# A change to a kernel

A Trainium2 kernel in raw Bass. Each change is traced through the code before it is run; then its result is given, and at the end why.

## The inputs

From the reference program:

~~~python
kernel_name = 'mk_adj_resnorm_d4_adj_r2_f97d93'
~~~

The reference program's inputs, by name, type and shape:

~~~text
x: float32 [64, 128, 64]
adj: float32 [64, 128, 128]
nodemask: bool [64, 128]
L0_gnn_W_pre: float32 [128, 64]
L0_gnn_b_pre: float32 [64]
L0_gnn_W_post: float32 [832, 64]
L0_gnn_b_post: float32 [64]
L1_gnn_weight: float32 [64, 64]
L1_gnn_bias: float32 [64]
L2_gnn_W1: float32 [64, 128]
L2_gnn_b1: float32 [128]
L2_gnn_W2: float32 [128, 64]
L2_gnn_b2: float32 [64]
~~~

## The kernel

This version passes the check below. Parts that the changes do not touch are left out, as marked.

~~~python
from contextlib import ExitStack
import numpy as np
import concourse.bass as bass
from concourse import mybir
ALU = mybir.AluOpType
ACT = mybir.ActivationFunctionType
AX = mybir.AxisListType
F32 = mybir.dt.float32
BF16 = mybir.dt.bfloat16
I32 = mybir.dt.int32
U8 = mybir.dt.uint8
B, N, D, H = 64, 128, 64, 128
G = 8
NG = B // G
PAIRS = G // 2
C = G * D
LN_EPS = 1e-5
PNA_EPS = 1e-5
AVG_D_LOG = 4.86
DILATE_ABOVE = 10.0
TAUS = (0.25, 0.5, 0.75)
QUANTILE_WEIGHTS = (0.25, 0.5, 0.25)
NEG_BIG = 1.0e9
EMPTY = 2.0 ** 30
# ... lines 25 to 27 left out
MEMBER = 128.0
CAP0 = (128, 128, 128, 128, 96, 72, 48, 32, 16, 16, 16, 16, 16)
CAP2 = (128, 128, 128, 128, 96, 72, 48, 32, 16, 16, 16)
K0, K2 = len(CAP0), len(CAP2)
OFF0 = [sum(CAP0[:k]) for k in range(K0)]
# ... lines 33 to 35 left out
KR0 = (K0 + 1) * G
STEPS2 = K2 + 2
RANKS = int(np.ceil(max(TAUS) * (K2 - 1))) + 1
INV, RATIO, AMP, ATT, RDEN, MASK, RDEN1 = range(7)
NF = 7
ROWW = 3 * NF + 1
# ... lines 42 to 64 left out
    for number, layer in enumerate(layers):
        for a, b, _, high in layer:
# ... lines 67 to 71 left out
        for a, b, _, high in layer:
# ... lines 73 to 85 left out
ORDER = """
# ... lines 87 to 95 left out
    g2:0@0 e2:0@0 g2:1@0 e2:1@0 g2:2@0 e2:2@0 g2:3@0 e2:3@0
    c2@-1 c2e@-1 c3@-1 z2@-1 n2q@-1 n2d@-1 n2r@-1 n2x@-1 xr@-1 c6@-1 z3@-1 n3q@-1 n3d@-1 n3r@-1 n3x@-1 sc@-1
    lc@2 lr@2 lx@1
# ... lines 99 to 108 stand in the diff
        def sb(name, shape, dt=F32):
            return ctx.enter_context(nc.sbuf_tensor(name, shape, dt))
        def sem(name):
            return ctx.enter_context(nc.semaphore(name))
        PG = [ctx.enter_context(nc.psum_tensor(f"ring{k}", [128, 512], F32)) for k in range(2)]
        PT = ctx.enter_context(nc.psum_tensor("relab", [128, 1024], F32))
        PQ = ctx.enter_context(nc.psum_tensor("pna", [128, 1024], F32))
        PZ = ctx.enter_context(nc.psum_tensor("rest", [128, 1024], F32))
# ... lines 117 to 119 left out
        full128 = sb("full128", [128, 128], BF16)
        onesb = sb("onesb", [128, 512], BF16)
        row0 = sb("row0", [128, 128], BF16)
        row0e = sb("row0e", [128, 128], BF16)
        nege = sb("nege", [128, D], BF16)
        tie = sb("tie", [128, 512], BF16)
        tie8 = sb("tie8", [128, G], BF16)
        place = sb("place", [128, N])
        thr = sb("thr", [128, K0 + 1, G])
        rows3 = sb("rows3", [128, 128], BF16)
        rowsel = sb("rowsel", [KR0, G, 128], BF16)
        pcol = sb("pcol", [KR0, W0], BF16)
        cap0 = sb("cap0", [KR0, 1])
        colsel = sb("colsel", [128, 2, 32], BF16)
        step_at = sb("step_at", [32, 1])
# ... lines 135 to 141 stand in the diff
        not_member = sb("not_member", [128, 1])
        base = sb("base", [128, B])
        weights = sb("weights", [128, wpack.shape[1]])
        bdx = sb("bdx", [128, 2, 3 * D])
        bdw = sb("bdw", [128, 2, D])
# ... lines 147 to 153 stand in the diff
        mask8 = sb("mask8", [128, B], U8)
        maskb = sb("maskb", [128, B], BF16)
        deg = sb("deg", [128, B])
        rows = sb("rows", [128, NF, B])
        rowlo = sb("rowlo", [128, NF, B])
        rowsb = sb("rowsb", [128, B, ROWW], BF16)
        rtmp = sb("rtmp", [128, 2, B])
        raw = weights[:, 0:9 * D].rearrange("p (k d) -> p k d", k=9)
        bdqp = weights[:, 9 * D:9 * D + 256]
        wat = weights[:, 9 * D + 256:9 * D + 384]
# ... lines 164 to 173 left out
        P = sb("P", [128, G, N])
# ... lines 175 to 179 left out
        nkS = sb("nkS", [KR0, NG])
# ... lines 181 to 192 left out
        ovs = sb("ovs", [32, PAIRS, N])
        hot = sb("hot", [128, G, W0], BF16)
        emp = sb("emp", [KR0, W0], BF16)
# ... lines 196 to 205 left out
        rp = sb("rp", [128, G, D])
        wv = sb("wv", [128, G, D])
        m4 = sb("m4", [128, G, 2, D])
        ys = sb("ys", [128, G // 2, 2, D])
        yy = sb("yy", [128, G // 2, D])
# ... lines 211 to 222 left out
        xr = sb("xr", [128, G, D])
        xo = sb("xo", [128, G, D])
        excess = sb("excess", [128, 4])
# ... lines 226 to 244 left out
        made = sem("made")
        logs_in, logs, rows_in, rows_ok = (sem(n) for n in ("logs_in", "logs", "rows_in", "rows_ok"))
        wdve, vps, wok = sem("wdve"), sem("vps"), sem("wok")
# ... lines 248 to 258 left out
        def before(eng, name, t, back=1, per=1, k=None):
            if t.fast and t.n >= back:
                eng.wait_ge(s[name], (t.n - back) * per + (per if k is None else k))
        def flat(ap):
            return ap.rearrange("p g d -> p (g d)")
        def bank(ps, k):
            return ps[:, k * 512:(k + 1) * 512]
        def parse(order):
            parsed = []
            for entry in order.split():
                name, lag = entry.split("@")
# ... lines 270 to 284 stand in the diff
                for j in range(2 if kind != "w" else 1):
                    at = 2 * k + j if kind != "w" else k
# ... lines 287 to 289 left out
        noted = dict(g0=count_fill("g0", 2 * G, "slot0"), g2=count_fill("g2", 2 * PAIRS, "slot2"),
                     wr=count_fill("w", RANKS, "weighed"))
# ... lines 292 to 304 left out
        CHUNK = 16
# ... lines 306 to 308 left out
        FIRST, OTHERS = slice(0, CHUNK), slice(CHUNK, B)
        def sync_fast(sp):
            part = sync_steps(sp)
# ... lines 312 to 324 left out
            sp.wait_ge(stored, 16 * B)
        def tensor_steps(pe):
# ... lines 327 to 333 left out
            def kc(t):
                pe.wait_ge(s["cm"], given(t))
                before(pe, "sgnT", t)
                new(PT[:, 0:G], identb[:, :], tie8[:, :])
                for g in range(G):
                    last = add(PT[:, g:g + 1], Cm[:, g, :], full128[:, 0:1])
# ... lines 340 to 345 stand in the diff
                last.then_inc(s["kb_ps"], 1)
            def yr(t):
                pe.wait_ge(s["P"], given(t))
# ... lines 349 to 352 left out
            def ap(t):
                pe.wait_ge(s["ysb"], given(t))
                for g in range(G):
                    last = new(cols(PT, g), P[:, g, :], Ysb[:, g, :])
                last.then_inc(s["ap_ps"], 1)
            def sm(t, b=0):
# ... lines 359 to 364 stand in the diff
                else:
                    pe.wait_ge(s["gt"], given(t))
# ... lines 367 to 379 left out
            def p1(t):
# ... lines 381 to 390 left out
            def va(t):
# ... lines 392 to 397 left out
                            add(PT[:, g * N + 32 * b:g * N + 32 * b + 32], Pb[:, g, :], dts[:, b, g, :])
                            last = add(PT[32 * b:32 * b + 32, g * N:(g + 1) * N], dts[:, b, g, :], Pb[:, g, :])
# ... lines 400 to 405 stand in the diff
                for a in range(2):
                    last = mm(PT[0:32, 0:512], colsel[:, a, :], validT[:, a:G:2, :], start=a == 0, stop=a == 1)
# ... lines 408 to 411 left out
            def xt(t):
                pe.wait_ge(s["P"], given(t))
                pe.wait_ge(xn_in, 16 * given(t))
                before(pe, "zf", t, 1, 2)
                for g in range(G):
                    a, c = g % 2, g // 2
                    last = new(PQ[64 * a:64 * a + 64, c * N:(c + 1) * N], xn[:, g, :], P[:, g, :])
# ... lines 419 to 424 stand in the diff
                        last = add(cols(PQ, c, 256), xT[:, c, :], bdqp)
                last.then_inc(s["qp_ps"], 1)
            def ss(t):
# ... lines 428 to 432 left out
            def mt(t):
# ... lines 434 to 438 left out
                last.then_inc(s["mT_ps"], 1)
            def g0(t, g):
# ... lines 441 to 446 stand in the diff
                        pe.wait_ge(s[last[0]], last[1])
                    new(PG[which][:, 0:hi - lo], rowsel[:, g, :], emp[:, lo:hi])
                    pe.wait_ge(s["hot0"], given(t, K0, slots_in))
# ... lines 450 to 453 left out
            def yl(t, h):
                pe.wait_ge(s["mTs"], given(t))
                pe.wait_ge(s["mx"], given(t))
                if h:
                    pe.wait_ge(s["zf"], given(t, 2, h))
# ... lines 459 to 466 left out
            def b1(t):
# ... lines 468 to 474 left out
            def b2(t):
# ... lines 476 to 480 left out
            def b3(t):
# ... lines 482 to 485 left out
            def g2(t, c):
                if c == 0:
                    pe.wait_ge(s["parts2"], given(t))
                for j, (lo, hi, slots_in) in enumerate(((0, SPLIT2, 3), (SPLIT2, W2, K2))):
# ... lines 490 to 494 left out
                    pe.wait_ge(s["hot2"], given(t, K2, slots_in))
                    for a in range(2):
                        add(ps[64 * a:64 * a + 64, 0:hi - lo], nege[:, :], hot[:, 2 * c + a, lo:hi])
                    for part in range(3):
                        for a in range(2):
                            done = add(ps[64 * a:64 * a + 64, 0:hi - lo], parts2[:, 2 * c + a, part, :],
                                       hot[:, 2 * c + a, lo:hi])
# ... lines 502 to 507 stand in the diff
                new(PG[which][:, 0:PAIRS * CAP2[r]], delta[:, r, :, :].rearrange("p a d -> p (a d)"),
                    sgnT[t.n % KEEP][:, :, 0:CAP2[r]]).then_inc(s["w_ps"], 1)
            def c2(t):
                ahead = min(t.n + 1, NG - 1) if t.fast else t.n
                pe.wait_ge(s["xT2"], ahead + 1)
                pe.wait_ge(s["z1"], ahead + 1)
# ... lines 514 to 517 left out
            def c3(t):
# ... lines 519 to 523 left out
            def c6(t):
# ... lines 525 to 528 left out
            def general0(t):
                pe.wait_ge(s["parts0"], given(t))
                with pe.Fori(0, N) as m:
                    pe.wait_ge(s["pick"], t.g * (2 * N) + m + 1)
                    for h in range(2):
                        new(PG[h][:, :], row0e[:, :], onesb[:, :])
                        for g in range(4 * h, 4 * h + 4):
                            at, src = cols(PG[h], g % 4), hot[:, g, 0:N]
# ... lines 537 to 561 left out
            return dict(kc=kc, kb=kb, yr=yr, ap=ap, sm=sm, p1=p1, dt=dt, va=va, p2=p2, cr=cr, xt=xt, qp=qp, ss=ss, mt=mt,
                        g0=g0, yl=yl, b1=b1, b2=b2, b3=b3, g2=g2, wr=wr, c2=c2, c3=c3, c6=c6,
# ... lines 564 to 574 stand in the diff
            A = nc.scalar.activation
            def rank(t):
# ... lines 577 to 583 left out
                last.then_inc(s["rank"], 1)
            def ysb(t):
                act.wait_ge(s["y_ps"], given(t))
                act.wait_ge(s["cm"], given(t))
                A(flat(Ysb[:, :, :]), PT[:, :], ACT.Copy).then_inc(s["ysb"], 1)
            def adj(t):
                act.wait_ge(s["ap_ps"], given(t))
                before(act, "z3_ps", t, KEEP)
                A(flat(adjP[t.n % KEEP][:, :, :]), PT[:, :], ACT.Copy).then_inc(s["adjP"], 1)
            def kn(t, b=0):
# ... lines 594 to 596 left out
                A(keyN[:, :, :], PT[:, 512:772].rearrange("p (k n) -> p k n", k=2)[:, :, 0:N], ACT.Relu,
                  bias=not_member[:, 0:1]).then_inc(s["keyN"], 1)
                A(dcol[:, :, :], PT[:, 640:770 + 130].rearrange("p (k n) -> p k n", k=2)[:, :, 0:2],
                  ACT.Copy).then_inc(s["dcol"], 1)
            def k1(t):
# ... lines 602 to 604 left out
            def dtc(t, b=0):
# ... lines 606 to 692 left out
            def n2q(t):
                before(act, "rd3", t)
                square(t, sqB, zB, ("z2", given(t)), "sq2")
            def n2r(t):
                root(t, stB, "rd2", "sd2")
            def n3q(t):
                square(t, sqB, zB, ("z3", given(t)), "sq3")
            def n3r(t):
                root(t, stB, "rd3", "sd3")
            def b1e(t):
                act.wait_ge(s["ax_ps"], given(t))
                before(act, "z1_ps", t)
                A(flat(AxT[:, :, :]), PZ[:, 0:512], ACT.Copy).then_inc(s["AxT"], 1)
            def b3e(t):
                act.wait_ge(s["xT2_ps"], given(t))
                before(act, "hT_ps", t, 2)
                A(flat(x2T[t.n % 2][:, :, :]), PZ[:, 0:512], ACT.Copy).then_inc(s["xT2"], 1)
            def xh(t):
                act.wait_ge(s["x2"], given(t))
                before(act, "g2_ps", t, 1, 2 * PAIRS)
                A(parts2[:, :, 0, :], x2[t.n % 2][:, :, :], ACT.Copy).then_inc(s["xh"], 1)
            def c2e(t):
# ... lines 715 to 718 left out
            return dict(rank=rank, ysb=ysb, adj=adj, kn=kn, k1=k1, dtc=dtc, vt=vt, k2=k2, sg=sg, xs=xs, qo=qo, ac=ac,
                        sd=sd, mts=mts, e0=e0, e2=e2, n0q=n0q, n0r=n0r, n1q=n1q, n1r=n1r, n2q=n2q, n2r=n2r, n3q=n3q,
                        n3r=n3r, b1e=b1e, b3e=b3e, xh=xh, c2e=c2e)
        def scalar_fast(act):
            part = scalar_steps(act)
# ... lines 724 to 732 stand in the diff
            def own(ins):
                count[0] += 1
# ... lines 735 to 770 stand in the diff
                V.memset(biasb[:, :, :], 0.0)
                V.memset(bdx[:, :, :], 0.0)
# ... lines 773 to 824 stand in the diff
                at = [rowsb[:, graphs, k * NF:(k + 1) * NF] for k in range(3)]
                src, low = (x[:, :, graphs].rearrange("p f b -> p b f") for x in (rows, rowlo))
                own(V.tensor_copy(at[0], src))
                own(V.tensor_tensor(low, src, at[0], ALU.subtract))
                own(V.tensor_copy(at[1], low))
                own(V.tensor_tensor(low, low, at[1], ALU.subtract))
                own(V.tensor_copy(at[2], low))
                pool.sem_inc(rows_ok, 1)
# ... lines 833 to 839 left out
            def pb(t):
                pool.wait_ge(s["P"], given(t))
                before(pool, "va_ps", t)
                V.tensor_copy(flat(Pb[:, :, :]), flat(P[:, :, :])).then_inc(s["Pb"], 1)
            def se(t):
                pool.wait_ge(s["p1_ps"], given(t))
                V.affine_select(out=selfT[:, :, :], in_=maskP[:, :, :], compare_op=ALU.not_equal, fill=1.0, base=0,
                                pattern=[[0, G], [-1, N]], channel_multiplier=1).then_inc(s["selfT"], 1)
            def sk(t, b=0):
# ... lines 849 to 873 left out
            def we(t):
# ... lines 875 to 878 left out
                V.tensor_tensor(wv[:, :, :], wv[:, :, :], QQ[:, :, 1, :], ALU.add).then_inc(s["we"], 1)
            def yy_(t, h):
                pool.wait_ge(s["ys"], given(t, 2, h + 1))
                if t.n or h:
                    pool.wait_ge(s["zf"], given(t, 2, h))
                V.tensor_tensor(yy[:, :, :], ys[:, :, 0, :], ys[:, :, 1, :], ALU.add).then_inc(s["yy"], 1)
            def p2p(t):
                pool.wait_ge(s["xh"], given(t))
                before(pool, "g2_ps", t, 1, 2 * PAIRS)
                parts(x2[t.n % 2][:, :, :], lambda k: parts2[:, :, k, :]).then_inc(s["parts2"], 1)
            def ov(t):
                pool.wait_ge(s["sgnT"], given(t))
                if t.n:
                    pool.wait_ge(s["ovs"], t.n)
                V.tensor_tensor(flat(ovs[:, :, :]), flat(ovs[:, :, :]), flat(sgnT[t.n % KEEP][:, :, :]),
                                ALU.add).then_inc(s["ovs"], 1)
            def xr_(t):
                pool.wait_ge(s["x3"], given(t))
                before(pool, "z3", t)
                V.tensor_tensor(xr[:, :, :], x3[:, :, :], factor(t, RDEN1), ALU.mult).then_inc(s["xr"], 1)
            def sc(t):
                pool.wait_ge(s["xo"], given(t))
                pool.wait_ge(s["rowP"], given(t))
                for g in range(G):
# ... lines 903 to 916 stand in the diff
            marks = {}
# ... lines 918 to 924 left out
            def own(ins):
                mark("own", ins)
                need("own")
# ... lines 928 to 931 left out
            def degrees(graphs):
                for k in range(graphs.start // CHUNK, graphs.stop // CHUNK):
                    dve.wait_ge(deg_in[k], 16)
                    own(V.tensor_reduce(deg[:, k * CHUNK:(k + 1) * CHUNK], chunk[k], AX.X, ALU.add))
                V.tensor_scalar(rtmp[:, 0, graphs], deg[:, graphs], 1.0, None, ALU.add).then_inc(logs_in, 1)
            def factors(graphs, number):
                dve.wait_ge(logs_in, number)
                own(V.reciprocal(rows[:, RDEN, graphs], rtmp[:, 0, graphs]))
                own(V.tensor_scalar(rows[:, RDEN, graphs], rows[:, RDEN, graphs], FLT_MAX, None, ALU.min))
                V.tensor_scalar(rows[:, RDEN1, graphs], rows[:, RDEN, graphs], 1.0, None, ALU.add)
                own(V.tensor_scalar(rows[:, RATIO, graphs], deg[:, graphs], 1.0, None, ALU.max))
                own(V.reciprocal(rows[:, INV, graphs], rows[:, RATIO, graphs]))
                own(V.tensor_tensor(rows[:, RATIO, graphs], deg[:, graphs], rows[:, INV, graphs], ALU.mult))
                dve.wait_ge(logs, number)
                own(V.tensor_scalar(rows[:, AMP, graphs], rtmp[:, 1, graphs], 1.0 / AVG_D_LOG, None, ALU.mult))
                own(V.tensor_scalar(rtmp[:, 0, graphs], rtmp[:, 1, graphs], PNA_EPS, None, ALU.max))
# ... lines 948 to 953 stand in the diff
                degrees(FIRST)
                factors(FIRST, 1)
# ... lines 956 to 962 stand in the diff
                own(V.tensor_scalar(rawmean[:, :], rawmean[:, :], 1.0 / D, None, ALU.mult))
                V.tensor_tensor(raw[:, :, :], raw[:, :, :], per_row(rawmean[:, :]), ALU.subtract).then_inc(wdve, 1)
                dve.wait_ge(wdve, 1)
# ... lines 966 to 973 left out
                for k in range(3):
                    own(V.tensor_copy(biasp[:, :, :], biasr[:, :, :]))
                    at = slice(32 * k, 32 * k + 1)
# ... lines 977 to 982 left out
                    for j in (2, 3):
                        V.tensor_copy(biasb[at, j, :].rearrange("p (g d) -> p g d", g=G),
# ... lines 985 to 998 stand in the diff
                at = tmp[0:32, 128:134].rearrange("p (h k) -> p h k", h=2)
                for k in range(3):
# ... lines 1001 to 1007 stand in the diff
                own(V.tensor_tensor(z[:, :, :, :], z[:, :, :, :], z1[:, :, :, :], ALU.max))
                own(V.tensor_scalar(z[:, :, :, :], z[:, :, :, :], -1.0, 1.0, ALU.mult, ALU.add))
# ... lines 1010 to 1021 left out
                dve.sem_inc(wok, 1)
            def cm_(t):
                dve.wait_ge(c_in, 16 * given(t))
                before(dve, "kb_ps", t)
                V.tensor_scalar(flat(Cm[:, :, :]), flat(Cc[:, :, :]), 0.0, None, ALU.is_gt).then_inc(s["cm"], 1)
            def kcn(t):
                dve.wait_ge(s["kc_ps"], given(t))
# ... lines 1029 to 1039 stand in the diff
                V.tensor_tensor(P[:, :, :], place[:, :].unsqueeze(1).broadcast_to([128, G, N]),
                                per_row(ssum[:, :], N), ALU.is_equal).then_inc(s["P"], 1)
            def nb(t, b=0):
                dve.wait_ge(s["ysb"], given(t))
                if t.dil(b) > 1:
                    dve.wait_ge(s["sm_ps"], t.dil(b) - 1)
                at = slice(32 * b, 32 * b + 32)
                V.scalar_tensor_tensor(out=nbY[:, :, :], in0=P[:, :, at], scalar=HUGE, in1=Ysb[:, :, at],
                                       op0=ALU.mult, op1=ALU.is_lt).then_inc(s["nbY"], 1)
            def mp(t):
                dve.wait_ge(s["adjP"], given(t))
                before(dve, "va_ps", t)
                V.tensor_scalar(flat(maskP[:, :, :]), flat(adjP[t.n % KEEP][:, :, :]), 0.0, None,
                                ALU.is_gt).then_inc(s["maskP"], 1)
            def rw(t):
# ... lines 1055 to 1064 left out
            def dr(t, b=0):
# ... lines 1066 to 1073 left out
                for blk in range(2):
                    last = V.scalar_tensor_tensor(out=drop[:, blk, :], in0=keyN[:, blk, :], scalar=skp[:, 5, blk:blk + 1],
                                                  in1=drop[:, blk, :], op0=ALU.is_equal, op1=ALU.add)
                last.then_inc(s["drop"], 1)
# ... lines 1078 to 1084 stand in the diff
                before(dve, "g2_ps", t, 1, 2 * PAIRS)
                for k in range(lo, hi):
                    V.tensor_scalar(hot[:, :, OFF0[k]:OFF0[k] + CAP0[k]], key1[:, :, 0:CAP0[k]], k + 1.0, None,
                                    ALU.is_equal).then_inc(s["hot0"], 1)
            def h2(t, lo, hi):
                dve.wait_ge(s["key2"], given(t))
                dve.wait_ge(s["g0_ps"], given(t, 2 * G))
                for k in range(lo, hi):
                    V.tensor_scalar(hot[:, :, OFF2[k]:OFF2[k] + CAP2[k]], key2[t.n % 2][:, :, 0:CAP2[k]], k + 1.0, None,
                                    ALU.is_equal).then_inc(s["hot2"], 1)
            def ng(t):
                dve.wait_ge(s["qh"], given(t))
                dve.wait_ge(s["parts0p"], given(t))
                V.tensor_scalar(parts0[:, :, :, 1, :].rearrange("p g k d -> p (g k) d"),
                                parts0[:, :, :, 0, :].rearrange("p g k d -> p (g k) d"), -1.0, None,
                                ALU.mult).then_inc(s["parts0"], 1)
            def me(t):
                dve.wait_ge(s["acs"], given(t))
                dve.wait_ge(s["rp"], given(t))
                before(dve, "mT_ps", t)
                V.tensor_tensor(m4[:, :, 0, :], rp[:, :, :], QQ[:, :, 0, :], ALU.add).then_inc(s["mean"], 1)
            def va2(t):
                dve.wait_ge(s["we"], given(t))
# ... lines 1108 to 1110 left out
            def tr(t):
                dve.wait_ge(s["slot0"], given(t, 2 * G))
                def at(k, n, c=None):
# ... lines 1114 to 1121 left out
                mark("wide", V.scalar_tensor_tensor(out=mxT, in0=at(0, 128), scalar=-NEG_BIG, in1=at(1, 128),
                                                    op0=ALU.max, op1=ALU.max))
# ... lines 1124 to 1158 left out
                V.tensor_tensor(flat(zF[:, :, :]), PZ[:, 512:1024], flat(x1[:, :, :]), ALU.add).then_inc(s["z1"], 1)
# ... lines 1160 to 1201 left out
            def z2_(t):
# ... lines 1203 to 1207 left out
                V.tensor_tensor(zB[:, :, :], zB[:, :, :], x2[t.n % 2][:, :, :], ALU.add).then_inc(s["z2"], 1)
            def n2d(t):
                summed(t, stB, sqB, "sq2", "rd2")
            def n2x(t):
# ... lines 1212 to 1214 left out
            def z3_(t):
# ... lines 1216 to 1218 left out
                dve.wait_ge(s["xr"], given(t))
                V.tensor_tensor(zB[:, :, :], zB[:, :, :], xr[:, :, :], ALU.add).then_inc(s["z3"], 1)
            def n3d(t):
                summed(t, stB, sqB, "sq3", "rd3")
            def n3x(t):
# ... lines 1224 to 1226 left out
            def restart():
                dve.wait_ge(s["chain_dve"], count[0])
                dve.sem_clear(s["chain_dve"])
                count[0] = 0
                marks.clear()
            def flip_fills():
                own(V.tensor_scalar(row0e[:, :], row0e[:, :], -1.0, None, ALU.mult))
                own(V.tensor_scalar(nege[:, :], nege[:, :], -1.0, None, ALU.mult))
# ... lines 1235 to 1249 stand in the diff
                own(V.tensor_scalar(earlier, earlier, 1.0, None, ALU.is_equal))
                dve.wait_ge(s["yl_ps"], given(t, 2))
# ... lines 1252 to 1254 left out
                for k in range(3):
                    own(V.tensor_scalar(post[:, k, :], cntN, -1.0, TAUS[k], ALU.add, ALU.mult))
                row = PG[0][:, :].rearrange("p (g d) -> p g d", g=G)
# ... lines 1258 to 1265 stand in the diff
                    own(V.tensor_tensor(one, mine, row, ALU.is_lt))
                    own(V.tensor_tensor(two, mine, row, ALU.is_le))
# ... lines 1268 to 1280 left out
                        else:
                            own(V.tensor_tensor(gsum[:, :, :], gsum[:, :, :], one, ALU.add))
# ... lines 1283 to 1289 stand in the diff
                V.tensor_tensor(x2T[t.n % 2][:, :, :], x2T[t.n % 2][:, :, :],
                                PT[:, 0:512].rearrange("p (c n) -> p c n", c=PAIRS), ALU.add).then_inc(s["o2T"], 1)
            def check_counts():
                own(V.tensor_reduce(excess[0:KR0, 2:3], nkS[:, :], AX.X, ALU.max))
                own(V.tensor_tensor(excess[0:KR0, 0:1], excess[0:KR0, 2:3], cap0[:, :], ALU.is_gt))
                dve.wait_ge(s["ovs"], NG)
# ... lines 1296 to 1301 left out
                own(V.tensor_reduce(excess[0:32, 1:2], tmp.rearrange("p c n -> p (c n)"), AX.X, ALU.max))
                V.tensor_tensor(excess[:, 3:4], excess[:, 0:1], excess[:, 1:2], ALU.max).then_inc(over_a, 1)
# ... lines 1304 to 1324 stand in the diff
            block.tensor(tensor_fast)
            block.scalar(scalar_fast)
# ... lines 1327 to 1342 left out
        with nc.If(any_over > 0):
            for n in range(NG, 2 * NG):
                t = Turn(n)
                with nc.Block() as block:
                    @block.sync
                    def _(sp):
                        part = sync_steps(sp)
# ... lines 1350 to 1360 left out
                        pool.sem_clear(s["chain_pool"])
# ... lines 1362 to 1364 left out
                        dve.sem_clear(s["chain_dve"])
# ... lines 1366 to 1373 left out
    x, adj = a["x"], a["adj"]
# ... lines 1375 to 1384 left out
        at = 9 * D
# ... lines 1386 to 1409 left out
~~~

## The check

Each version is built for the chip and then run in the instruction-level simulator with its race detector on. The run must end, and the outputs must be finite and agree with the reference within bounds. A version can fail by a data race, a semaphore race, a deadlock, NaN or inf, wrong values, a read of memory that it has not written, or a refusal by the build. The simulator fills memory that was never written with NaN and refuses most reads of bytes that still belong to an earlier tile.

## Change 1, to the kernel above

~~~diff
--- before.py
+++ after.py
@@ -99,10 +99,10 @@
 """
 def only(names):
     return " ".join(x for x in ORDER.split() if x.partition("@")[0].partition(":")[0] in names.split())
-TENSOR_ORDER = only("kc kb yr ap sm p1 dt va p2 cr xt qp ss mt g0 yl b1 b2 b3 g2 wr c2 c3 c6")
-SCALAR_ORDER = only("rank ysb adj kn k1 dtc vt k2 sg xs qo ac sd mts e0 e2 n0q n0r n1q n1r n2q n2r n3q n3r b1e b3e xh c2e")
-VECTOR_ORDER = only("cm kcn P nb mp rw dr em h0 ng me va2 tr ys zf n0d n0x z1 n1d n1x h2 so wg ag z2 n2d n2x z3 n3d n3x")
-GPSIMD_ORDER = only("pb se sk p0 rp we yy p2p ov xr sc")
+TENSOR_ORDER = "pre:0@1 " + only("kc kb yr ap sm p1 dt va p2 cr xt qp ss mt g0 yl b1 b2 b3 g2 wr c2 c3 c6")
+SCALAR_ORDER = "pre:0@1 pre:1@0 " + only("rank ysb adj kn k1 dtc vt k2 sg xs qo ac sd mts e0 e2 n0q n0r n1q n1r n2q n2r n3q n3r b1e b3e xh c2e")
+VECTOR_ORDER = "pre:0@1 pre:1@1 pre:2@1 pre:3@1 pre:4@0 pre:5@0 " + only("cm kcn P nb mp rw dr em h0 ng me va2 tr ys zf n0d n0x z1 n1d n1x h2 so wg ag z2 n2d n2x z3 n3d n3x")
+GPSIMD_ORDER = "pre:0@1 pre:1@1 pre:2@1 pre:3@0 " + only("pb se sk p0 rp we yy p2p ov xr sc")
 SYNC_ORDER = only("lc lr lx")
 def adj_kernel(nc, x_nat, adj_rows, adj_cols, node_mask, wpack, wrows, out):
     with ExitStack() as ctx:
@@ -135,7 +135,11 @@
         cap2 = sb("cap2", [32, 1])
         steps_of = sb("steps_of", [32, 4])
         parity = sb("parity", [32, 2])
-        rank_no = sb("rank_no", [32, RANKS])
+        rank_no = sb("rank_no", [KR0, N])
+        row_no = sb("row_no", [KR0, 1], I32)
+        row_bits = sb("row_bits", [KR0, 4], I32)
+        row_is = sb("row_is", [KR0, 4])
+        slot_is = sb("slot_is", [KR0, K0])
         sel8 = sb("sel8", [KR0, G])
         delta = sb("delta", [32, RANKS, 2, D], BF16)
         eps = sb("eps", [128, 2])
@@ -147,7 +151,6 @@
         wmm = sb("wmm", [128, 3 * D])
         biasr = sb("biasr", [128, 4, D])
         biasm = sb("biasm", [128, 4])
-        biaso = sb("biaso", [128, 4, D])
         biasp = sb("biasp", [128, 4, D], BF16)
         biasb = sb("biasb", [128, 4, 512], BF16)
         rawmean = sb("rawmean", [128, 9])
@@ -270,15 +273,13 @@
                 name, _, which = name.partition(":")
                 parsed.append((name, [int(k) for k in which.split("-") if k], int(lag)))
             return parsed
-        def pipeline(order, part, between={}):
+        def pipeline(order, part):
             todo = parse(order)
             low, high = min(x[2] for x in todo), max(x[2] for x in todo)
             for number in range(-high, NG - low):
                 for name, which, lag in todo:
                     if 0 <= number + lag < NG:
                         part[name](Turn(number + lag), *which)
-                if number + high in between:
-                    between[number + high]()
         ring, fills = {}, []
         def count_fill(kind, per, ended):
             def note(t, k):
@@ -340,6 +341,7 @@
                 last.then_inc(s["kc_ps"], 1)
             def kb(t):
                 pe.wait_ge(s["kcN"], given(t))
+                pe.wait_ge(made, 2)
                 for h in range(2):
                     new(bank(PT, h), row0[:, :], tie[:, :])
                     last = add(bank(PT, h), full128[:, :], flat(Cm[:, 4 * h:4 * h + 4, :]))
@@ -359,6 +361,7 @@
                 pe.wait_ge(s["Pb"], given(t))
                 pe.wait_ge(s["adjP"], given(t))
                 pe.wait_ge(rows_ok, 1 if t.g < 2 else 2)
+                pe.wait_ge(made, 3)
                 pe.wait_ge(s["nbY"], t.dil(b))
                 if b:
                     pe.wait_ge(s["dts"], t.dil(b - 1))
@@ -400,6 +403,7 @@
                 last.then_inc(s["va_ps"], 1)
             def p2(t):
                 pe.wait_ge(s["validT"], given(t))
+                pe.wait_ge(made, 4)
                 places(validT, "p2_ps")
             def cr(t):
                 pe.wait_ge(s["key2"], given(t))
@@ -419,6 +423,7 @@
                 last.then_inc(s["xT_ps"], 1)
             def qp(t):
                 pe.wait_ge(s["xTs"], given(t))
+                pe.wait_ge(wok, 1)
                 for h in range(2):
                     new(bank(PQ, h), rows3[:, :], biasb[:, 0, :])
                     for c in (2 * h, 2 * h + 1):
@@ -441,6 +446,7 @@
                 if g == 0:
                     pe.wait_ge(s["parts0"], given(t))
                     pe.wait_ge(s["emp"], given(t))
+                    pe.wait_ge(wok, 2)
                 for j, (lo, hi, slots_in) in enumerate(((0, SPLIT0, 4), (SPLIT0, W0, K0))):
                     which, last = ring["g0", t.n, 2 * g + j]
                     if last:
@@ -502,6 +508,7 @@
                     done.then_inc(s["g2_ps"], 1)
             def wr(t, r):
                 pe.wait_ge(s["sgnT"], given(t))
+                pe.wait_ge(wok, 3)
                 which, last = ring["w", t.n, r]
                 if last:
                     pe.wait_ge(s[last[0]], last[1])
@@ -564,11 +571,12 @@
                         general0=general0, general2=general2)
         def tensor_fast(pe):
             part = tensor_steps(pe)
+            def pre(t, k):
+                if t.n == 0:
+                    pe.wait_ge(wdve, 1)
+                    nc.tensor.matmul(PZ[:, 0:3 * D], wat, flat(raw[:, 6:9, :]), start=True, stop=True).then_inc(vps, 1)
             pe.wait_ge(made, 1)
-            pe.wait_ge(wdve, 1)
-            nc.tensor.matmul(PQ[:, 0:3 * D], wat, flat(raw[:, 6:9, :]), start=True, stop=True).then_inc(vps, 1)
-            pe.wait_ge(wok, 1)
-            pipeline(TENSOR_ORDER, part)
+            pipeline(TENSOR_ORDER, dict(part, pre=pre))
             pe.wait_ge(over_a, 1)
             nc.tensor.transpose(PZ[0:1, 0:128], excess[:, 3:4], ident[:, :]).then_inc(over_b, 1)
         def scalar_steps(act):
@@ -724,9 +732,11 @@
             def logarithm(graphs, number):
                 act.wait_ge(logs_in, number)
                 nc.scalar.activation(rtmp[:, 1, graphs], rtmp[:, 0, graphs], ACT.Ln).then_inc(logs, 1)
-            act.wait_ge(made, 1)
-            logarithm(FIRST, 1)
-            pipeline(SCALAR_ORDER, part, {0: lambda: logarithm(OTHERS, 2)})
+            def pre(t, k):
+                if t.n == 0:
+                    logarithm((FIRST, OTHERS)[k], k + 1)
+            act.wait_ge(made, 3)
+            pipeline(SCALAR_ORDER, dict(part, pre=pre))
         def gpsimd_steps(pool):
             V = nc.gpsimd
             count = [0]
@@ -735,36 +745,36 @@
                 ins.then_inc(s["chain_pool"], 1)
                 pool.wait_ge(s["chain_pool"], count[0])
             def constants():
+                own(V.memset(onesb[:, :], 1.0))
+                V.memset(full128[:, :], 128.0)
                 own(V.memset(ident[:, :], 0.0))
                 own(V.affine_select(out=ident[:, :], in_=ident[:, :], compare_op=ALU.not_equal, fill=1.0,
                                     base=0, pattern=[[-1, 128]], channel_multiplier=1))
                 V.tensor_copy(identb[:, :], ident[:, :])
-                own(V.memset(onesb[:, :], 1.0))
-                V.memset(full128[:, :], 128.0)
+                own(V.iota(tie8[:, :], [[0, G]], base=127, channel_multiplier=-1, allow_small_or_imprecise_dtypes=True))
+                pool.sem_inc(made, 1)
+                V.memset(row0[:, :], 0.0)
+                own(V.memset(tie[:, :], 0.0))
+                own(V.memset(row0[0:1, :], 1.0))
+                own(V.iota(tie[0:1, :], [[0, 4], [-1, 128]], base=127, channel_multiplier=0,
+                           allow_small_or_imprecise_dtypes=True))
+                V.iota(place[:, :], [[2, N]], base=-126, channel_multiplier=0, allow_small_or_imprecise_dtypes=True)
+                own(V.iota(thr[:, :, :], [[-128, K0 + 1], [0, G]], base=-128, channel_multiplier=0,
+                           allow_small_or_imprecise_dtypes=True))
+                own(V.tensor_scalar(thr[:, :, :], thr[:, :, :], 0.5, None, ALU.add))
+                pool.sem_inc(made, 1)
+                V.iota(base[:, :], [[N, B]], base=0, channel_multiplier=0, allow_small_or_imprecise_dtypes=True)
+                V.iota(rowsb[:, :, ROWW - 1], [[0, B]], base=0, channel_multiplier=1,
+                       allow_small_or_imprecise_dtypes=True)
                 V.memset(umx[:, 0:1], 1.0)
                 V.memset(umx[:, 129:130], 1.0)
+                V.memset(not_member[:, :], -MEMBER)
+                V.memset(eps[:, 0:1], PNA_EPS)
+                V.memset(eps[:, 1:2], LN_EPS)
                 own(V.affine_select(out=umx[:, 1:129], in_=onesb[:, 0:128], compare_op=ALU.is_ge, fill=0.0,
                                     base=0, pattern=[[1, 128]], channel_multiplier=-1))
                 own(V.affine_select(out=umx[:, 1:129], in_=umx[:, 1:129], compare_op=ALU.not_equal, fill=MEMBER + 1.0,
                                     base=0, pattern=[[-1, 128]], channel_multiplier=1))
-                V.memset(row0[:, :], 0.0)
-                own(V.memset(tie[:, :], 0.0))
-                own(V.memset(row0[0:1, :], 1.0))
-                V.iota(tie[0:1, :], [[0, 4], [-1, 128]], base=127, channel_multiplier=0,
-                       allow_small_or_imprecise_dtypes=True).then_inc(s["chain_pool"], 1)
-                count[0] += 1
-                pool.wait_ge(s["chain_pool"], count[0])
-                V.iota(tie8[:, :], [[0, G]], base=127, channel_multiplier=-1, allow_small_or_imprecise_dtypes=True)
-                V.iota(place[:, :], [[2, N]], base=-126, channel_multiplier=0, allow_small_or_imprecise_dtypes=True)
-                own(V.iota(thr[:, :, :], [[-128, K0 + 1], [0, G]], base=-128, channel_multiplier=0,
-                           allow_small_or_imprecise_dtypes=True))
-                V.tensor_scalar(thr[:, :, :], thr[:, :, :], 0.5, None, ALU.add)
-                V.memset(not_member[:, :], -MEMBER)
-                V.memset(eps[:, 0:1], PNA_EPS)
-                V.memset(eps[:, 1:2], LN_EPS)
-                V.iota(base[:, :], [[N, B]], base=0, channel_multiplier=0, allow_small_or_imprecise_dtypes=True)
-                V.iota(rowsb[:, :, ROWW - 1], [[0, B]], base=0, channel_multiplier=1,
-                       allow_small_or_imprecise_dtypes=True)
                 own(V.memset(rows3[:, :], 0.0))
                 for k in range(3):
                     own(V.memset(rows3[32 * k:32 * k + 1, :], 1.0))
@@ -773,52 +783,16 @@
                 own(V.memset(bdw[:, :, :], 0.0))
                 pool.sem_inc(made, 1)
             def tables():
+                V.iota(row_no[:, :], [[0, 1]], base=0, channel_multiplier=1)
+                V.iota(rank_no[:, :], [[1, N]], base=0, channel_multiplier=0, allow_small_or_imprecise_dtypes=True)
+                V.memset(ovs[:, :, :], 0.0)
+                V.memset(excess[:, :], 0.0)
+                V.memset(nege[:, :], -EMPTY)
                 own(V.memset(row0e[:, :], 0.0))
                 own(V.memset(row0e[0:1, :], EMPTY))
-                V.memset(nege[:, :], -EMPTY)
-                V.memset(ovs[:, :, :], 0.0)
-                V.memset(excess[:, :], 0.0)
                 own(V.memset(colsel[:, :, :], 0.0))
                 for a in range(2):
-                    V.memset(colsel[:, a, a:2 * STEPS2:2], 1.0)
-                V.memset(step_at[:, :], 0.5 - (STEPS2 - 1))
-                V.memset(cap2[:, :], -126.0)
-                V.memset(steps_of[:, 0:1], 0.0)
-                V.memset(steps_of[:, 1:2], 0.0)
-                V.memset(steps_of[:, 2:3], 0.5)
-                V.memset(steps_of[:, 3:4], -0.5)
-                V.memset(parity[:, :], 0.0)
-                V.memset(sel8[:, :], 0.0)
-                own(V.memset(cap0[:, :], 0.0))
-                def stair(tile, k, value, wide):
-                    return V.affine_select(out=tile, in_=tile, compare_op=ALU.is_ge, fill=float(value),
-                                           base=-wide * (k + 1), pattern=[[0, 1]], channel_multiplier=1)
-                for k in range(STEPS2 - 2, -1, -1):
-                    stair(step_at[:, :], k, 0.5 - k, 2)
-                    stair(cap2[:, :], k, 2 * (CAP2[k - 1] if k else N) - 126, 2)
-                    stair(steps_of[:, 0:1], k, k - 1 if k else K2 - 1, 2)
-                    stair(steps_of[:, 1:2], k, k - 2 if k else 0, 2)
-                    stair(steps_of[:, 3:4], k, -0.5 if k > 1 else 0.0, 2)
-                    V.affine_select(out=parity[:, :], in_=parity[:, :], compare_op=ALU.not_equal, fill=1.0,
-                                    base=-2 * k, pattern=[[-1, 2]], channel_multiplier=1)
-                    own(V.iota(rank_no[:, :], [[1, RANKS]], base=0, channel_multiplier=0,
-                               allow_small_or_imprecise_dtypes=True))
-                for k in range(K0 - 1, -1, -1):
-                    stair(cap0[:, :], k, CAP0[k], G)
-                    own(V.affine_select(out=sel8[:, :], in_=sel8[:, :], compare_op=ALU.not_equal, fill=1.0,
-                                        base=-G * k, pattern=[[-1, G]], channel_multiplier=1))
-                V.tensor_copy(rowsel[:, :, :], sel8[:, :].unsqueeze(2).broadcast_to([KR0, G, 128]))
-                def each_slot(do):
-                    for k in range(K0):
-                        last = do(k, pcol[:, OFF0[k]:OFF0[k] + CAP0[k]])
-                    own(last)
-                each_slot(lambda k, at: V.iota(at, [[1, CAP0[k]]], base=0, channel_multiplier=0,
-                                               allow_small_or_imprecise_dtypes=True))
-                each_slot(lambda k, at: V.affine_select(out=at, in_=at, compare_op=ALU.is_ge, fill=-1.0, base=-G * k,
-                                                        pattern=[[0, CAP0[k]]], channel_multiplier=1))
-                each_slot(lambda k, at: V.affine_select(out=at, in_=at, compare_op=ALU.is_ge, fill=-1.0,
-                                                        base=G * k + G - 1, pattern=[[0, CAP0[k]]],
-                                                        channel_multiplier=-1))
+                    own(V.memset(colsel[:, a, a:2 * STEPS2:2], 1.0))
                 pool.sem_inc(made, 1)
             def split_rows(graphs, number):
                 pool.wait_ge(rows_in, number)
@@ -903,14 +877,15 @@
                     nc.gpsimd.indirect_dma_start(
                         out=out, out_offset=bass.IndirectOffsetOnAxis(ap=idx[t.n % ROWKEEP][:, g:g + 1], axis=0),
                         in_=xo[:, g, :], in_offset=None).then_inc(stored, 16)
-            return dict(constants=constants, tables=tables, split_rows=split_rows, pb=pb, se=se, sk=sk, p0=p0, rp=rpd,
+            once = (constants, lambda: split_rows(FIRST, 1), tables, lambda: split_rows(OTHERS, 2))
+            def pre(t, k):
+                if t.n == 0:
+                    once[k]()
+            return dict(pre=pre, pb=pb, se=se, sk=sk, p0=p0, rp=rpd,
                         we=we, yy=yy_, p2p=p2p, ov=ov, xr=xr_, sc=sc)
         def gpsimd_fast(pool):
             part = gpsimd_steps(pool)
-            part["constants"]()
-            part["split_rows"](FIRST, 1)
-            part["tables"]()
-            pipeline(GPSIMD_ORDER, part, {0: lambda: part["split_rows"](OTHERS, 2)})
+            pipeline(GPSIMD_ORDER, part)
         def vector_steps(dve):
             V = nc.vector
             count = [0]
@@ -948,6 +923,7 @@
                 own(V.reciprocal(rtmp[:, 1, graphs], rtmp[:, 0, graphs]))
                 V.tensor_scalar(rows[:, ATT, graphs], rtmp[:, 1, graphs], AVG_D_LOG, None, ALU.mult).then_inc(rows_in, 1)
             def prepare():
+                dve.wait_ge(made, 3)
                 dve.wait_ge(mask_in, 16)
                 V.tensor_copy(maskb[:, :], mask8[:, :])
                 own(V.tensor_copy(rows[:, MASK, :], mask8[:, :]))
@@ -956,7 +932,7 @@
             def weigh_in():
                 dve.wait_ge(w_in, 16)
                 dve.wait_ge(bias_in, 16)
-                dve.wait_ge(made, 1)
+                dve.wait_ge(made, 3)
                 V.tensor_tensor(raw[0:64, 0, :], raw[0:64, 0, :], ident[0:64, 0:64], ALU.add)
                 own(V.tensor_tensor(raw[64:128, 0, :], raw[64:128, 0, :], ident[64:128, 64:128], ALU.add))
                 own(V.tensor_reduce(rawmean[:, :], raw[:, :, :], AX.X, ALU.add))
@@ -985,14 +961,51 @@
                                       biasp[at, j:j + 1, :].broadcast_to([1, G, D]))
                     own(V.tensor_tensor(biasr[:, :, :], biasr[:, :, :], biasp[:, :, :], ALU.subtract))
                 dve.wait_ge(vps, 1)
-                v = PQ[:, 0:3 * D].rearrange("p (f d) -> p f d", f=3)
+                v = PZ[:, 0:3 * D].rearrange("p (f d) -> p f d", f=3)
                 for a in range(2):
                     at = slice(64 * a, 64 * a + 64)
                     V.tensor_tensor(bdx[at, a, 0:D], v[at, 0, :], raw[at, 0, :], ALU.add)
                     own(V.tensor_copy(bdx[at, a, D:3 * D].rearrange("p (f d) -> p f d", f=2), v[at, 1:3, :]))
                 dve.sem_inc(wok, 1)
+            def tables():
+                dve.wait_ge(made, 4)
+                for k, (how, by) in enumerate(((ALU.logical_shift_right, 3), (ALU.bitwise_and, 7),
+                                               (ALU.logical_shift_right, 1), (ALU.bitwise_and, 1))):
+                    last = V.tensor_scalar(row_bits[:, k:k + 1], row_no[:, :], by, None, how)
+                own(last)
+                own(V.tensor_copy(row_is[:, :], row_bits[:, :]))
+                slot, graph = row_is[:, 0:1], row_is[:, 1:2]
+                step, odd = row_is[0:32, 2:3], row_is[0:32, 3:4]
+                V.tensor_scalar(slot_is[:, :], rank_no[:, 0:K0], slot, None, ALU.is_equal)
+                own(V.tensor_scalar(sel8[:, :], rank_no[:, 0:G], graph, None, ALU.is_equal))
+                V.tensor_copy(rowsel[:, :, :], sel8[:, :].unsqueeze(2).broadcast_to([KR0, G, 128]))
+                for k in range(K0):
+                    V.tensor_scalar(pcol[:, OFF0[k]:OFF0[k] + CAP0[k]], rank_no[:, 0:CAP0[k]], 1.0, slot_is[:, k:k + 1],
+                                    ALU.add, ALU.mult)
+                V.tensor_scalar(step_at[:, :], step, -1.0, 0.5, ALU.mult, ALU.add)
+                V.tensor_scalar(parity[:, 0:2], rank_no[0:32, 0:2], odd, None, ALU.is_equal)
+                V.tensor_scalar(steps_of[:, 1:2], step, -2.0, 0.0, ALU.add, ALU.max)
+                V.memset(steps_of[:, 2:3], 0.5)
+                V.tensor_scalar(steps_of[:, 3:4], step, 1.5, -0.5, ALU.is_gt, ALU.mult)
+                V.tensor_scalar(cap0[:, :], slot, 0.0, 128.0, ALU.mult, ALU.add)
+                V.tensor_scalar(cap2[:, :], step, 0.0, 2.0 * 128 - 126, ALU.mult, ALU.add)
+                V.tensor_scalar(steps_of[:, 0:1], step, 0.5, float(K2), ALU.is_lt, ALU.mult)
+                own(V.tensor_scalar(row_is[0:32, 1:2], step, K2 + 0.5, None, ALU.is_lt))
+                V.tensor_tensor(parity[:, :], parity[:, :], row_is[0:32, 1:2].broadcast_to([32, 2]), ALU.mult)
+                V.scalar_tensor_tensor(out=steps_of[:, 0:1], in0=step, scalar=-1.0, in1=steps_of[:, 0:1],
+                                       op0=ALU.add, op1=ALU.add)
+                for k in range(1, K0 + 1):
+                    less = CAP0[k - 1] - (CAP0[k] if k < K0 else 0)
+                    if less:
+                        own(V.tensor_scalar(row_is[:, 1:2], slot, k - 0.5, -float(less), ALU.is_gt, ALU.mult))
+                        own(V.tensor_tensor(cap0[:, :], cap0[:, :], row_is[:, 1:2], ALU.add))
+                for k in range(1, K2 + 1):
+                    less = CAP2[k - 1] - (CAP2[k] if k < K2 else 0)
+                    if less:
+                        own(V.tensor_scalar(row_is[0:32, 1:2], step, k + 0.5, -2.0 * less, ALU.is_gt, ALU.mult))
+                        own(V.tensor_tensor(cap2[:, :], cap2[:, :], row_is[0:32, 1:2], ALU.add))
+                dve.sem_inc(wok, 1)
             def rank_weights():
-                dve.wait_ge(made, 2)
                 tmp = flat(zB[:, :, :])
                 z = tmp[0:32, 0:6 * RANKS].rearrange("p (h k r) -> p h k r", h=2, k=3)
                 z1 = tmp[0:32, 256:256 + 6 * RANKS].rearrange("p (h k r) -> p h k r", h=2, k=3)
@@ -1001,7 +1014,7 @@
                     V.tensor_scalar(at[:, :, k], steps_of[:, 0:2], TAUS[k], None, ALU.mult)
                 own(V.memset(tmp[0:32, 140:141], 0.0))
                 for h in range(2):
-                    last = V.tensor_tensor(z[:, h, :, :], rank_no[:, :].unsqueeze(1).broadcast_to([32, 3, RANKS]),
+                    last = V.tensor_tensor(z[:, h, :, :], rank_no[0:32, 0:RANKS].unsqueeze(1).broadcast_to([32, 3, RANKS]),
                                            at[:, h, :].unsqueeze(2).broadcast_to([32, 3, RANKS]), ALU.subtract)
                 own(last)
                 own(V.tensor_scalar(z1[:, :, :, :], z[:, :, :, :], -1.0, None, ALU.mult))
@@ -1029,11 +1042,13 @@
                 before(dve, "rank", t)
                 before(dve, "sm_ps", t)
                 V.tensor_scalar(kcN[:, :], PT[:, 0:G], -1.0, 0.5, ALU.mult, ALU.add).then_inc(s["kcN"], 1)
+                dve.wait_ge(made, 2)
                 dve.wait_ge(s["kcN"], given(t))
                 V.tensor_tensor(gt[:, :, :], kcN[:, :].unsqueeze(1).broadcast_to([128, K0 + 1, G]), thr[:, :, :],
                                 ALU.is_le).then_inc(s["gt"], 1)
             def P_(t):
                 dve.wait_ge(s["rank"], given(t))
+                dve.wait_ge(made, 2)
                 before(dve, "ap_ps", t)
                 before(dve, "xT_ps", t)
                 before(dve, "Pb", t)
@@ -1078,7 +1093,7 @@
             def em(t):
                 dve.wait_ge(s["rowP"], given(t))
                 before(dve, "g0_ps", t, 1, 2 * G)
-                V.tensor_scalar(emp[:, :], pcol[:, :], nkS[:, t.g:t.g + 1], -EMPTY, ALU.is_ge,
+                V.tensor_scalar(emp[:, :], pcol[:, :], nkS[:, t.g:t.g + 1], -EMPTY, ALU.is_gt,
                                 ALU.mult).then_inc(s["emp"], 1)
             def h0(t, lo, hi):
                 dve.wait_ge(s["key1"], given(t))
@@ -1235,15 +1250,15 @@
             def general0(t):
                 dve.wait_ge(s["key1"], given(t))
                 own(V.memset(mxT, -NEG_BIG))
+                restart()
                 with dve.Fori(0, N) as m:
-                    restart()
                     V.tensor_scalar(hot[:, :, 0:N], key1[:, :, :], 0.0, ident[:, bass.ds(m, 1)], ALU.is_gt,
                                     ALU.mult).then_inc(s["pick"], 1)
                     dve.wait_ge(s["gen_ps"], t.g * N + m + 1)
                     for h in range(2):
                         own(V.tensor_tensor(mxT[:, 4 * h:4 * h + 4, :], mxT[:, 4 * h:4 * h + 4, :],
                                             PG[h][:, :].rearrange("p (g n) -> p g n", g=4), ALU.max))
-                restart()
+                    restart()
                 dve.sem_inc(s["mx"], 1)
             def general2(t):
                 own(V.tensor_tensor(earlier, umx[:, 1:129], identb[:, :], ALU.subtract))
@@ -1258,8 +1273,8 @@
                 ranks = PG[1][:, :].rearrange("p (g d) -> p g d", g=G)
                 mine = x2[t.n % 2][:, :, :]
                 one, two = gtmp[:, 0, :, :], gtmp[:, 1, :, :]
+                restart()
                 with dve.Fori(0, N) as m:
-                    restart()
                     V.tensor_copy(pick, identb[:, bass.ds(m, 1)].broadcast_to([128, N])).then_inc(s["pick"], 1)
                     dve.wait_ge(s["row_ps"], t.g * N + m + 1)
                     own(V.tensor_copy(vcol, PT[:, 0:G]))
@@ -1283,7 +1298,7 @@
                     own(V.tensor_tensor(gsum[:, :, :], gsum[:, :, :], per_row(vcol), ALU.mult))
                     own(V.tensor_tensor(gsum[:, :, :], gsum[:, :, :], row, ALU.mult))
                     own(V.tensor_tensor(gmax[:, :, :], gmax[:, :, :], gsum[:, :, :], ALU.add))
-                restart()
+                    restart()
                 dve.sem_inc(s["gagg"], 1)
                 dve.wait_ge(s["agT_ps"], t.g + 1)
                 dve.wait_ge(s["xT2"], given(t))
@@ -1304,21 +1319,17 @@
                 dve.wait_ge(over_b, 1)
                 own(V.tensor_reduce(over[0:1, :], PZ[0:1, 0:128], AX.X, ALU.max))
                 V.tensor_copy(overi[0:1, :], over[0:1, :]).then_inc(over_c, 1)
-            return dict(prepare=prepare, weigh_in=weigh_in, rank_weights=rank_weights, degrees=degrees, factors=factors,
-                        flip_fills=flip_fills, cm=cm_, kcn=kcn, P=P_, nb=nb, mp=mp, rw=rw, dr=dr, em=em, h0=h0, h2=h2,
+            once = (prepare, weigh_in, tables, rank_weights, lambda: degrees(OTHERS), lambda: factors(OTHERS, 2))
+            def pre(t, k):
+                if t.n == 0:
+                    once[k]()
+            return dict(pre=pre, flip_fills=flip_fills, cm=cm_, kcn=kcn, P=P_, nb=nb, mp=mp, rw=rw, dr=dr, em=em, h0=h0, h2=h2,
                         ng=ng, me=me, va2=va2, tr=tr, ys=ys_, zf=zf_, n0d=n0d, n0x=n0x, z1=z1_, n1d=n1d, n1x=n1x, so=so,
                         wg=wg, ag=ag, z2=z2_, n2d=n2d, n2x=n2x, z3=z3_, n3d=n3d, n3x=n3x, general0=general0,
                         general2=general2, check_counts=check_counts)
         def vector_fast(dve):
             part = vector_steps(dve)
-            dve.wait_ge(made, 1)
-            part["prepare"]()
-            part["weigh_in"]()
-            def others():
-                part["rank_weights"]()
-                part["degrees"](OTHERS)
-                part["factors"](OTHERS, 2)
-            pipeline(VECTOR_ORDER, part, {0: others})
+            pipeline(VECTOR_ORDER, part)
             part["check_counts"]()
         with nc.Block() as block:
             block.sync(sync_fast)
~~~

### Trace

1. Hunks in order.
 - Orders gain `pre:k` entries.
 - `rank_no` grows to [KR0, N]. New: `row_no`, `row_bits`, `row_is`, `slot_is`. `biaso` goes.
 - `pipeline` loses `between`.
 - PE gains waits in kb (`made` 2), sm (`made` 3), p2 (`made` 4), qp, g0 and wr (`wok` 1, 2, 3). The weight matmul moves from PQ to PZ, into `pre`.
 - Scalar waits `made` 3; its logarithms move into `pre`.
 - GpSimd constants are reordered with three `made` increments; its tables shrink, with a fourth.
 - Vector: `prepare` and `weigh_in` wait `made` 3, a new `tables` is added, kcn and P wait `made` 2, and emp uses `is_gt`.
 - general0 and general2 move `restart()`.

2. Does `pre` come first? The removed `between` used `number + high == 0`, meaning after the first trip. The new entries with lag 0 open number 0. If high is 1, the setup opens number -1 and the OTHERS work keeps its old place. Lines 87 to 95 with the other lags are left out; a GpSimd entry at lag 2 would run before the constants, but no printed line shows one. Entries c2 to sc have lag -1, and only sync's lc and lr show lag 2. Nothing printed breaks this order.

3. Do the setup waits form a cycle?
 - GpSimd constants wait for nobody and raise `made` to 1, 2, 3.
 - Vector's prepare needs `made` 3, then raises `logs_in` to 1. Scalar, past `made` 3, answers `logs` 1, and Vector raises `rows_in` to 1.
 - GpSimd's split_rows(FIRST) passes, then its tables raise `made` to 4.
 - Vector's weigh_in raises `wdve`; PE's `pre` answers with `vps`; `wok` becomes 1. Vector's tables wait `made` 4, then `wok` is 2. rank_weights ends with `wok` 3.
 - At number 0, Vector's degrees(OTHERS) raises `logs_in` to 2, Scalar's `pre:1` answers, and GpSimd's split_rows(OTHERS) follows.
 - At number -1 PE handles t.g 0 and needs only `rows_ok` 1; t.g 1 needs the same, since 16 graphs are two groups.
 The chain has no cycle.

4. Is PZ overwritten before Vector reads `v`? Pipeline work on Vector starts with cm, after the first four `pre` blocks in its queue, and kc waits on `s["cm"]`. The printed PE consumers then depend on cm or on P, issued after weigh_in's own waits. The output is 192 fp32 columns, inside bank 0. The move to PZ is ordered by `cm` and `vps`.

5. Are the constants written before their new thresholds? At `made` 1: onesb, full128, identb and tie8; the own'd tie8 iota follows the others, and kc needs exactly these. At `made` 2: row0, tie, place and thr; the last thr op is now owned. kb, kcn and P use them. At `made` 3: umx, eps, not_member, rows3, bdx, biasb. At `made` 4: row_no, rank_no, row0e, nege, colsel. cr reads colsel, and p2's wait is on the same queue; g0's `wok` 2 covers row0e through Vector's `made` 4 wait. Each printed reader has its threshold.

6. Vector `tables`, dependencies. KR0 is 112. `own(last)` closes row_bits; `own(V.tensor_copy(row_is...` closes row_is; own(sel8) follows slot_is, so pcol's pointer scalar is fresh. `own(V.tensor_scalar(row_is[0:32, 1:2]...` stands after parity, cap0, cap2 and steps_of[:, 0:1], and its wait precedes their in-place updates. Is the later rewrite of `row_is[:, 1:2]` a hazard against the parity read? k = 1, 2 and 3 give less = 0; the first rewrite is k = 4, with the steps_of op between them, and the Trainium skill's page set gives VectorE a strict FIFO queue. This is a write after a read at the same addresses on that queue; the skill's stale measurement concerns reads after writes. No printed line makes it fail.

7. Do the table values agree?
 - cap0: slot 3 gives 128, slot 4 gives 96, slot 12 gives 16, slot 13 gives 0. The old stair gives the same.
 - cap2: steps 0 and 1 give 130; step 5 gives 2·96 - 126 = 66, where 96 is CAP2[4]; step 12 gives -126. Same.
 - steps_of column 0: step 0 gives 11 - 1 = 10, step 5 gives 4. Same for steps 0 to 11; later steps differ.
 - column 1: step 1 was -1 and is now 0. Column 3 is 0 there in both versions, so if it weighs column 1 the difference vanishes; the multiply is left out.
 - parity covers steps 0 to 11 in both versions, so steps 12 and up get zero.
 - step_at rows 26 to 31 become -12.5 or lower instead of -11.5; colsel has no column there, so the sum is 0 and the sign is negative either way.

8. Does emp change? pcol was p inside its slot and -1 elsewhere; it is now p + 1 and 0. `p + 1 > nk` equals `p >= nk` for whole counts. For other rows 0 > nk is false for nk ≥ 0. Values up to 128 are exact in bf16. sel8 now has ones in rows 104 to 111, where slot_is is zero for all 13 slots, so emp is zero there and the g0 matmul does not change. If hidden lines build nkS from sel8, those rows could only request the general path, since cap0 is 0 there.

9. Are the new operands legal? The shifts and `bitwise_and` go int32 to int32 on VectorE, where raw-bit mode is exact; the copy to fp32 holds values up to 111. Pointer scalars are fp32 [P, 1]. All start at partition 0. Space: rank_no grows by 476 bytes and the new tensors take about 88, against biaso's 1024 freed. Whether a hidden line still names `biaso` is not visible.

10. The general loops. Before, `restart()` at the body head waited on the count from before the loop in every trip. Now one restart precedes the loop, and each trip ends by waiting for its own increments and clearing. Trips 0, 64 and 127 each begin at 0 and end at 0 with count 0, which matches the traced body.

11. No printed line yields a fault. The riskiest new access is PE's use of `rowsel` built by Vector, closed by `pe.wait_ge(wok, 2)`; next come the hidden lags and hidden uses of renamed buffers. The forecast is a pass.

Verdict before the run: it passes the check (chance of passing: 77 in 100).

### Result

The version failed with a data race.

~~~text
RaceCondition: Single-core race (core 0)
WRITE(row_is) without proper synchronization with prior op READ(row_is) which is DVE instruction #83, but this WRITE is only synchronized with DVE instructions through #82.
Prior Instruction I-5787 : DVE TensorTensor wait:S[chain_dve]>=29 out=[dt.float32@parity_set:[[2, 32], [1, 2]]] in=[dt.float32@parity_set:[[2, 32], [1, 2]], dt.float32@row_is_set+1:[[4, 32], [0, 2]]] op=AluOpType.mult 
Current Instruction I-5789 : DVE TensorScalarPtr out=[dt.float32@row_is_set+1:[[4, 112], [1, 1]]] in=[dt.float32@row_is_set:[[4, 112], [1, 1]], 3.5, -32] op0=AluOpType.is_gt reverse0=False op1=AluOpType.mult reverse1=False apply_transpose=False is_tensor_scalar_addr=False is_scalar_tensor_tensor=False is_tensor_tensor_scan=False negate_second_output=False  update:S[chain_dve]++1
~~~

## Trying a fix

The message names a write of `row_is` column 1 over 112 rows with 3.5 and -32: the first rewrite in the `cap0` loop, at k = 4, where `less` is 128 - 96. The prior op is the `parity` multiply, DVE #83, which reads that column. The last `own` before it closes #82, the `K2 + 0.5` comparison; neither the multiply nor the `scalar_tensor_tensor` on `steps_of` is waited for. Step 6 saw this write after read and wrongly let queue order settle it. The change's new `tables` on Vector set it off. A repair needs a wait between #83 and the rewrite. Owning the `steps_of` operation covers the earlier multiply too, before either loop. Both loop operations are already owned, and the earlier reader of `graph`, `sel8`, also is.

~~~diff
--- before.py
+++ after.py
@@ -993,6 +993,6 @@
                 own(V.tensor_scalar(row_is[0:32, 1:2], step, K2 + 0.5, None, ALU.is_lt))
                 V.tensor_tensor(parity[:, :], parity[:, :], row_is[0:32, 1:2].broadcast_to([32, 2]), ALU.mult)
-                V.scalar_tensor_tensor(out=steps_of[:, 0:1], in0=step, scalar=-1.0, in1=steps_of[:, 0:1],
-                                       op0=ALU.add, op1=ALU.add)
+                own(V.scalar_tensor_tensor(out=steps_of[:, 0:1], in0=step, scalar=-1.0, in1=steps_of[:, 0:1],
+                                           op0=ALU.add, op1=ALU.add))
                 for k in range(1, K0 + 1):
                     less = CAP0[k - 1] - (CAP0[k] if k < K0 else 0)
~~~

The added wait follows the completion of the `steps_of` operation, and with it the `parity` read, so the k = 4 write is ordered after #83. `own` raises its own count, so later thresholds shift together, and `restart()` uses the same count. No buffer grows. The remaining risk is a second fault hidden by this early stop: constants used by left-out Scalar or PE lines, or the moved restarts. That keeps the chance below certainty. Chance of passing: 83 in 100.

The patched version passed the check.

The run confirms that the race on `row_is` is gone and that no further fault stood behind it in this check; it was not run on a chip. The patch cures the fault with one real wait. That wait also covers the `steps_of` operation, which writes a buffer no `row_is` rewrite touches, so the multiply alone could be owned instead. Nothing of the change is given up. The moved restarts were not tested alone.

## Why change 1 failed

The rule: a later Vector write over bytes that it does not itself read but that an earlier Vector operation reads needs a wait or an explicit drain covering that read. This comes from the check's own message, which does not accept queue order as synchronisation. Before the change these lines had no such column: GpSimd built the tables with `affine_select` and no `row_is` scratch.

Chip harm is not settled. The Trainium skill's VectorE page measures stale reads after writes and removes them with one intervening DVE operation; here the order is a write after a read, with one operation between.

The trace in hindsight. Step 6 reached the exact pair and closed it wrongly: "This is a write after a read at the same addresses on that queue" and "No printed line makes it fail". It took a strict FIFO queue as proof of order and treated the measured read-after-write case as the only danger, although the check includes a race detector. Its phrase "page set" cited no rule that clears a write after a read.

The printed code would have shown it. In `tables`, the earlier read of column 1 of `row_is` is fenced: `own(V.tensor_scalar(sel8...` reads `graph` from column 1 and is waited for before that column is rewritten, and within the k loop `own(V.tensor_tensor(cap0...` fences each read before the next rewrite. Listing the increments between the `parity` read and the k = 4 rewrite would have given none; the patched version has one.

Step 11 repeats the error: "No printed line yields a fault" is false for this same pair, and the access it calls riskiest was not the one that failed. Two slips did no harm: in step 5 kc reads `identb`, `tie8` and `full128` but not `onesb`, and in step 9 the copied `row_bits` reach only 55 (111 shifted right by 1), not 111. The recounts of steps 7 and 8 hold, but step 7 leaves out that column 1 of `steps_of` also changes at steps 12 to 15, from 0 to 10 through 13; `parity` is zero in those rows in both versions.

To carry over. When new Vector code reuses a scratch column, find for each rewrite that does not itself read the column the last read of that column and, before the rewrite, a wait or an explicit drain that covers that read; for such a rewrite, sharing an in-order queue does not satisfy this race detector, even with one operation between.
